# A change to a kernel

A Trainium2 kernel in raw Bass. Each change is traced through the code before it is run; then its result is given, and at the end why.

## The inputs

From the reference program:

~~~python
kernel_name = 'mk_decoder_preln_d4_seqx_r8_040d6f'
~~~

The reference program's inputs, by name, type and shape:

~~~text
x: float32 [8, 128, 128]
ctx_1024: float32 [8, 128, 128]
mask_BxS2_bf1: bool [8, 128]
L0_attn_ln_w: float32 [128]
L0_attn_ln_b: float32 [128]
L0_attn_W_in: float32 [128, 512]
L0_attn_conv_w: float32 [256, 1, 4]
L0_attn_conv_b: float32 [256]
L0_attn_W_xproj: float32 [256, 136]
L0_attn_W_dt: float32 [8, 256]
L0_attn_b_dt: float32 [256]
L0_attn_A_log: float32 [256, 64]
L0_attn_D: float32 [256]
L0_attn_W_out: float32 [256, 128]
L0_xattn_W_q: float32 [128, 128]
L0_xattn_W_kv: float32 [128, 256]
L0_xattn_W_c: float32 [128, 128]
L0_ffn_gate_weight: float32 [8, 128]
L0_ffn_w_gate: float32 [8, 64, 128]
L0_ffn_w_up: float32 [8, 64, 128]
L0_ffn_w_down: float32 [8, 128, 64]
L0_ffn_ws_gate: float32 [128, 128]
L0_ffn_ws_up: float32 [128, 128]
L0_ffn_ws_down: float32 [128, 128]
L1_attn_qkv_w: float32 [384, 128]
L1_attn_qkv_b: float32 [384]
L1_attn_proj_w: float32 [128, 128]
L1_attn_proj_b: float32 [128]
L1_attn_rel_pos_emb: float32 [255, 128]
L1_xattn_W: float32 [128, 256]
L1_xattn_b: float32 [128]
L1_ffn_Wg: float32 [128, 16]
L1_ffn_bg: float32 [16]
L1_ffn_bias: float32 [16]
L1_ffn_W1: float32 [16, 128, 256]
L1_ffn_b1: float32 [16, 256]
L1_ffn_W2: float32 [16, 256, 128]
L1_ffn_b2: float32 [16, 128]
L2_attn_wq: float32 [128, 128]
L2_attn_wk: float32 [128, 32]
L2_attn_wv: float32 [128, 32]
L2_attn_wo: float32 [128, 128]
L2_xattn_w_sim: float32 [384]
L2_xattn_b_sim: float32 [1]
L2_xattn_W_qv: float32 [512, 128]
L2_xattn_b_qv: float32 [128]
L2_ffn_ln1_w: float32 [128]
L2_ffn_ln1_b: float32 [128]
L2_ffn_ln2_w: float32 [128]
L2_ffn_ln2_b: float32 [128]
L2_ffn_Wqkv: float32 [128, 384]
L2_ffn_bqkv: float32 [384]
L2_ffn_Wo: float32 [128, 128]
L2_ffn_bo: float32 [128]
L2_ffn_gate_W: float32 [128, 8]
L2_ffn_fc1_w: float32 [8, 512, 128]
L2_ffn_fc1_b: float32 [8, 512]
L2_ffn_fc2_w: float32 [8, 128, 512]
L2_ffn_fc2_b: float32 [8, 128]
L3_attn_W_attn: float32 [128, 256]
L3_attn_b_attn: float32 [256]
L3_attn_W_k2: float32 [128, 128]
L3_attn_b_k2: float32 [128]
L3_attn_W_proj: float32 [128, 128]
L3_attn_b_proj: float32 [128]
L3_xattn_Wq: float32 [128, 128]
L3_xattn_bq: float32 [128]
L3_xattn_Wk: float32 [128, 128]
L3_xattn_bk: float32 [128]
L3_xattn_Wv: float32 [128, 128]
L3_xattn_bv: float32 [128]
L3_xattn_Wo: float32 [128, 128]
L3_xattn_bo: float32 [128]
L3_ffn_shared_up: float32 [512, 128]
L3_ffn_shared_gate: float32 [512, 128]
L3_ffn_shared_down: float32 [128, 512]
L3_ffn_routed_up: float32 [7, 512, 128]
L3_ffn_routed_gate: float32 [7, 512, 128]
L3_ffn_routed_down: float32 [7, 128, 512]
L3_ffn_router_w: float32 [7, 128]
~~~

## The kernel

This version passes the check below. Parts that the changes do not touch are left out, as marked.

~~~python
from contextlib import ExitStack
import numpy as np
import concourse.bass as bass
from concourse import mybir
F32 = mybir.dt.float32
BF16 = mybir.dt.bfloat16
U8 = mybir.dt.uint8
U32 = mybir.dt.uint32
ACT = mybir.ActivationFunctionType
ALU = mybir.AluOpType
AX = mybir.AxisListType
B, S, D = 8, 128, 128
T = B * S
HALF = 512
H, DH = 16, 8
HG = 4
NG = H // HG
# ... lines 18 to 58 left out
SMALL = [("head_mask", HG), ("causal", S), ("strict", S), ("flip", S), ("causal_flip", S), ("row1", 1), ("iota16", 16), ("iota128", 128),
# ... lines 60 to 80 left out
class Model:
    def __init__(self, nc, ctx, dram):
        self.nc, self.dram = nc, dram
        self.n_norm = self.n_attn = self.n_tail = self.n_moe = self.n_route = 0
        def sb(name, shape, dt=F32):
            return ctx.enter_context(nc.sbuf_tensor(name, shape, dt))
        def sem(name):
            return ctx.enter_context(nc.semaphore(name))
        self.X = sb("X", [S, B, D])
# ... lines 90 to 102 left out
        self.causal = lambda g, b: [(self.identb[:], bcast_mid(self.causalb[:], HG))]
        self.strict = lambda g, b: [(self.identb[:], bcast_mid(self.strictb[:], HG))]
        self.rel = sb("rel", [128, 2, D])
        self.pos_bias = sb("pos_bias", [S, H, S])
# ... lines 107 to 117 left out
        self.kh_ready, self.scored, self.maxed, self.shifted = (sem(n) for n in ("kh_ready", "scored", "maxed", "shifted"))
        self.exped, self.p_turned, self.pt_copied = sem("exped"), sem("p_turned"), sem("pt_copied")
        self.weighed, self.po_copied, self.turned_back = sem("weighed"), sem("po_copied"), sem("turned_back")
# ... lines 121 to 135 left out
        self.sb, self.sem = sb, sem
# ... lines 137 to 149 left out
def bcast_last(ap, n):
    return ap.unsqueeze(2).to_broadcast([ap.shape[0], ap.shape[1], n])
def start_stage(nc, m):
    d = m.dram
    with nc.Block() as block:
        @block.sync
        def _(sp):
            sp.dma_start(m.X[:], d["x"]).then_inc(m.loaded_x, 16)
# ... lines 158 to 187 left out
def norm_stage(nc, m, src, dst, weight=None, bias=None):
    with ExitStack() as ctx:
        norm = Norm(nc, m, ctx, src, dst, weight, bias)
        norm.emit(ctx.enter_context(nc.Block()))
class Norm:
    def __init__(self, nc, m, ctx, src, dst, weight=None, bias=None):
        n = m.n_norm
        m.n_norm += 1
        self.nc, self.m, self.n, self.src, self.dst, self.weight, self.bias = nc, m, n, src, dst, weight, bias
        self.stats = ctx.enter_context(nc.sbuf_tensor(f"stats{n}", [S, B, 6], F32))
        self.mv = ctx.enter_context(nc.sbuf_tensor(f"mv{n}", [S, B, 2], F32))
        self.ve = ctx.enter_context(nc.sbuf_tensor(f"ve{n}", [S, B], F32))
        self.rstd = ctx.enter_context(nc.sbuf_tensor(f"rstd{n}", [S, B], F32))
        self.ps = ctx.enter_context(nc.psum_tensor(f"norm_ps{n}", [D, T], F32))
    def emit(self, block, complete=None):
        nc, m, n, src, dst, ps = self.nc, self.m, self.n, self.src, self.dst, self.ps
        stats, mv, ve, rstd, weight, bias = self.stats, self.mv, self.ve, self.rstd, self.weight, self.bias
        HB = B // 2
        def copy_turned(engine, half):
            out, in_ = m.XNT[:, half * HALF:(half + 1) * HALF], ps[:, half * HALF:(half + 1) * HALF]
            if engine is nc.vector:
                if weight is None:
                    nc.vector.tensor_copy(out, in_)
                else:
                    nc.vector.tensor_scalar(out, in_, weight, bias, ALU.mult, ALU.add)
            elif weight is None:
                nc.scalar.activation(out, in_, ACT.Copy)
            else:
                nc.scalar.activation(out, in_, ACT.Identity, bias=bias, scale=weight)
        @block.vector
        def _(dve):
# ... lines 219 to 230 left out
            for b in range(B):
                if b % HB == 0:
                    dve.wait_ge(m.rstd_ready, 2 * n + b // HB + 1)
                nc.vector.tensor_scalar(dst[:, b, :], src[:, b, :], mv[:, b, 0:1], rstd[:, b:b + 1],
                                        ALU.subtract, ALU.mult).then_inc(m.normed, 1)
# ... lines 236 to 254 left out
def project(nc, m, jobs):
    with ExitStack() as ctx:
# ... lines 257 to 274 left out
        def _(act):
            for u, (j, half) in enumerate(units):
                out, weights, sources, bias, func = (*jobs[j], None)[:5]
# ... lines 278 to 282 left out
                if bias is None:
                    c = nc.scalar.activation(out, in_, func or ACT.Copy)
                else:
                    c = nc.scalar.activation(out, in_, func or ACT.Identity, bias=bias)
                c.then_inc(m.evac, 1)
def attention_inputs(nc, m, parts, v_source=None, v_weight=None, v_bias=None, turn=None, fresh=False):
# ... lines 289 to 291 left out
    with ExitStack() as ctx:
# ... lines 293 to 304 left out
        heads = lambda a: a.rearrange("p b (h d) -> p b h d", h=H)
# ... lines 306 to 323 left out
        def copy_values(half, with_bias):
            bs = slice(4 * half, 4 * half + 4)
            out, in_ = m.V[:, bs, :, 0:DH], heads(pv[:, bs, :])
            if with_bias:
                bias = v_bias.rearrange("p (h d) -> p h d", h=H).unsqueeze(1).to_broadcast([S, B // 2, H, DH])
                nc.vector.tensor_tensor(out, in_, bias, ALU.add)
            else:
                nc.scalar.activation(out, in_, ACT.Copy)
        @block.vector
        def _(dve):
            if turn:
                for u, (j, half) in enumerate(units):
# ... lines 336 to 338 left out
                    nc.vector.tensor_tensor(out, product[0], turn[0](half), ALU.mult)
                    nc.vector.tensor_tensor(swapped[u][:], product[1], turn[1](half), ALU.mult).then_inc(m.evac, 1)
# ... lines 341 to 357 left out
        def _(act):
            if not turn:
                for u, (j, half) in enumerate(units):
                    out, bias = parts[j][0][:, cols(half)], parts[j][3]
                    act.wait_ge(m.proj, base_p + u + 1)
                    nc.scalar.activation(out, ps[u % slots][0][:], ACT.Identity, bias=bias).then_inc(m.evac, 1)
            if v_source is not None and v_bias is None:
                for half in range(2):
                    act.wait_ge(m.value_done, base_v + half + 1)
                    copy_values(half, False)
def attend(nc, m, QT, KT, O, bias, beside=None):
    call = m.n_attn
    m.n_attn += 1
    U0, B0 = call * B * NG, call * B
    UNITS = B * NG
    scale = float(DH) ** -0.5
    with ExitStack() as ctx:
        sb = lambda name, shape, dt=F32: ctx.enter_context(nc.sbuf_tensor(f"{name}_a{call}", shape, dt))
        ps = lambda name, shape: ctx.enter_context(nc.psum_tensor(f"{name}{call}", shape, F32))
        KH = [sb(f"KH{i}", [D, HG, S]) for i in range(2)]
# ... lines 378 to 384 stand in the diff
        block = ctx.enter_context(nc.Block())
        ident = m.w("ident")
        @block.gpsimd
        def _(pool):
            for b in range(B):
                if beside is not None and b >= 2:
                    beside(pool, b - 2)
                if b >= 2:
                    pool.wait_ge(m.scored, U0 + (b - 1) * NG)
                nc.gpsimd.tensor_tensor(KH[b % 2][:], bcast_mid(KT[:, b * S:(b + 1) * S], HG),
                                        bcast_last(m.w("head_mask"), S), ALU.mult).then_inc(m.kh_ready, 1)
        @block.tensor
# ... lines 397 to 403 stand in the diff
                g, b = u % NG, u // NG
                rows = slice(32 * g, 32 * g + 32)
                if g == 0:
                    pe.wait_ge(m.kh_ready, B0 + b + 1)
                nc.tensor.matmul(scores[u % 4][:], QT[rows, b * S:(b + 1) * S], KH[b % 2][rows, :, :], start=False,
                                 stop=True).then_inc(m.scored, 1)
            def turn(u):
                pe.wait_ge(m.exped, U0 + u + 1)
                if u >= 2:
                    pe.wait_ge(m.pt_copied, U0 + u - 1)
                for j in range(HG):
                    t = nc.tensor.transpose(PT[u % 2][:, j, :], shifted[u % 4][:, j, :], ident)
                t.then_inc(m.p_turned, 1)
            def weigh(u):
                g, b = u % NG, u // NG
                pe.wait_ge(m.pt_copied, U0 + u + 1)
                if g == 0 and b >= 1:
                    pe.wait_ge(m.po_copied, B0 + b)
                for j in range(HG):
                    t = nc.tensor.matmul(PO[32 * j:32 * j + 32, g, :], m.V[:, b, g * HG + j, :], PTs[u % 4][:, j, :],
                                         start=True, stop=True)
                t.then_inc(m.weighed, 1)
            def turn_back(b):
# ... lines 427 to 429 left out
                for g in range(NG):
# ... lines 431 to 440 left out
            for u in range(0, UNITS, 2):
                turn(u)
                turn(u + 1)
                if u + 4 < UNITS:
                    add_bias(u + 4)
                    add_bias(u + 5)
                if u % NG == 2 and u >= NG:
                    turn_back(u // NG - 1)
                if u + 4 < UNITS:
                    score(u + 4)
                    score(u + 5)
                if u >= 2:
                    weigh(u - 2)
                    weigh(u - 1)
            weigh(UNITS - 2)
            weigh(UNITS - 1)
# ... lines 457 to 495 stand in the diff
                    act.wait_ge(m.turned_back, B0 + b - 1)
                nc.scalar.activation(POs[b % 2][:], PO[:], ACT.Copy).then_inc(m.po_copied, 1)
            m.load_table(act, ACT.Exp)
            for u in range(0, UNITS, 2):
                exp(u)
# ... lines 501 to 508 stand in the diff
    n = m.n_tail
    m.n_tail += 1
    with ExitStack() as ctx:
        OT = ctx.enter_context(nc.sbuf_tensor(f"OT{n}", [D, T], F32))
        ps = ctx.enter_context(nc.psum_tensor(f"tail_t{n}", [D, T], F32))
        py = ctx.enter_context(nc.psum_tensor(f"tail_y{n}", [S, B, D], F32))
        norm = Norm(nc, m, ctx, *(norm or (m.X, m.XN)))
        block = ctx.enter_context(nc.Block())
        base_p, base_e = m.n_proj, m.n_evac
        m.n_proj += 4
        m.n_evac += 2
        halves = [slice(0, HALF), slice(HALF, T)]
        @block.tensor
        def _(pe):
            for b in range(B):
# ... lines 524 to 533 left out
        def _(act):
            for half in range(2):
                act.wait_ge(m.proj, base_p + half + 1)
                nc.scalar.activation(OT[:, halves[half]], ps[:, halves[half]], ACT.Copy).then_inc(m.evac, 1)
        @block.vector
        def _(dve):
            if bias_row is not None:
                m.dve_steps.done(dve, nc.vector.scalar_tensor_tensor(
                    out=Y[:], in0=bcast_mid(bias_row, B), scalar=bias_times, in1=Y[:], op0=ALU.mult, op1=ALU.add))
# ... lines 543 to 548 left out
class EarlyWork:
    def __init__(self, nc, m, ctx, ps):
        self.nc, self.m, self.ps = nc, m, ps[0:H, 0:2 * S]
        self.table = ctx.enter_context(nc.sbuf_tensor("table", [128, 2, H], F32))
        self.tableT = ctx.enter_context(nc.sbuf_tensor("tableT", [H, 2 * S], F32))
        self.mask = m.O[:].rearrange("p b d -> p (b d)")
    def emit(self, block):
# ... lines 556 to 561 left out
        def _(sp):
# ... lines 563 to 565 left out
            sp.dma_start(m.pos_bias[:], bass.AP(tab.tensor, tab.offset, [[1, S], [2 * S, H], [1, S]])
                         ).then_inc(m.bias_loaded, 16)
        @block.vector
        def _(dve):
            dve.wait_ge(m.loaded_rest, 96)
            nc.vector.tensor_reduce(table[:], m.rel[:].rearrange("p c (h d) -> p c h d", h=H), AX.X,
# ... lines 572 to 580 left out
        def _(act):
            act.wait_ge(m.loaded_rest, 96)
            nc.scalar.activation(mask, m.mask8[:], ACT.Copy).then_inc(widened, 1)
            act.wait_ge(widened, 1)
            nc.scalar.activation(m.q_mask[0:1, :], mask[0:1, :], ACT.Copy)
            nc.scalar.activation(m.k_mask[0:1, :], mask[0:1, :], ACT.Copy, scale=BIG)
            act.wait_ge(turned, 1)
            nc.scalar.activation(tableT[:], ps, ACT.Copy).then_inc(copied, 1)
        @block.gpsimd
        def _(pool):
            pool.wait_ge(widened, 1)
            view = mask.rearrange("p (b s) -> p b s", b=B)
            for out, name in ((m.masked_cos, "rope0c"), (m.masked_sin, "rope0s")):
                nc.gpsimd.tensor_tensor(out[:], view, bcast_mid(m.w(name), B), ALU.mult)
            for out, name in ((m.causalb, "causal"), (m.strictb, "strict"), (m.flipb, "flip")):
                nc.gpsimd.tensor_copy(out[:], m.w(name))
def add_products(nc, m, terms, bias_row=None):
    with ExitStack() as ctx:
        py = ctx.enter_context(nc.psum_tensor(f"sum_y{m.n_proj}", [S, B, D], F32))
        norm = Norm(nc, m, ctx, m.X, m.XN)
# ... lines 601 to 611 left out
        def _(dve):
            if bias_row is not None:
                m.dve_steps.done(dve, nc.vector.tensor_tensor(m.X[:], m.X[:], bcast_mid(bias_row, B), ALU.add))
        def add(dve, half):
            dve.wait_ge(m.proj, base + half + 1)
            bs = slice(4 * half, 4 * half + 4)
            return m.dve_steps.sem, m.dve_steps.inc(
                nc.vector.tensor_tensor(m.X[:, bs, :], m.X[:, bs, :], py[:, bs, :], ALU.add))
        norm.emit(block, add)
def mamba_stage(nc, m):
    norm_stage(nc, m, m.X, m.XN)
    norm_stage(nc, m, m.XN, m.O, m.w("ln_w"), m.w("ln_b"))
    with ExitStack() as outer:
        sb = lambda name, shape, dt=F32: outer.enter_context(nc.sbuf_tensor(name, shape, dt))
# ... lines 626 to 636 left out
def mamba_inputs(nc, m, u, gate, delta, du, A, BC, y):
    with ExitStack() as ctx:
        sb = lambda name, shape, dt=F32: ctx.enter_context(nc.sbuf_tensor(name, shape, dt))
# ... lines 640 to 685 left out
        def _(act):
            for h in halves:
                for c in range(IC):
                    act.wait_ge(x_done, h * IC + c + 1)
                    nc.scalar.activation(padded[c][:, h * HB:(h + 1) * HB, TAPS - 1:],
                                         Xp[c][:].rearrange("p (b s) -> p b s", b=HB), ACT.Copy).then_inc(x_copied, 1)
# ... lines 692 to 699 left out
            for h in halves:
                act.wait_ge(dt_done, h + 1)
                nc.scalar.activation(dt_low[:, cols[h]], DTp[:], ACT.Copy).then_inc(dt_copied, 1)
# ... lines 703 to 705 left out
                nc.scalar.activation(BCf[:, cols[h]], BCp[:], ACT.Copy).then_inc(bc_copied, 1)
                for c in range(IC):
                    act.wait_ge(delta_done, h * IC + c + 1)
                    nc.scalar.activation(delta[:, c, cols[h]], Dp[c][:], ACT.Identity,
                                         bias=m.w("b_dt")[:, c:c + 1]).then_inc(delta_copied, 1)
            act.wait_ge(bc_copied, 2)
            for rows, out in ((is_b, BC[0]), (is_c, BC[1])):
                nc.scalar.activation(out[rows, :], BCf[rows, :], ACT.Copy).then_inc(high_ready, 1)
            for h in halves:
                act.wait_ge(low_ready, h + 1)
                nc.scalar.activation(e[:, :, cols[h]], low[:, :, cols[h]], ACT.Exp).then_inc(e_ready, 1)
            a = A[:].rearrange("p c n -> p (c n)")
            m.act_steps.done(act, nc.scalar.activation(a, m.w("A_log"), ACT.Exp))
            nc.scalar.activation(a, a, ACT.Copy, scale=-1.0)
# ... lines 720 to 723 left out
            nc.scalar.activation(mid[:], rest[:], ACT.Copy).then_inc(mid_ready, 1)
            act.wait_ge(u_ready, 2)
            nc.scalar.activation(y[:, 0, :], u[:, 0, :], ACT.Copy, scale=m.w("Dskip")[:, 0:1])
            act.wait_ge(mid_ready, 1)
            nc.scalar.activation(BC[0][is_c, :], mid[is_b, :], ACT.Copy)
            nc.scalar.activation(BC[1][is_b, :], mid[is_c, :], ACT.Copy)
        @block.vector
        def _(dve):
# ... lines 732 to 734 left out
            for h in halves:
                for k in range(TAPS):
                    for c in range(IC):
# ... lines 738 to 743 left out
                        if k == 0:
                            t = nc.vector.tensor_scalar(out, tap, conv_w[:, c, 0:1], m.w("conv_b")[:, c:c + 1],
                                                        ALU.mult, ALU.add)
                        else:
                            t = nc.vector.scalar_tensor_tensor(out=out, in0=tap, scalar=conv_w[:, c, k:k + 1],
                                                               in1=out, op0=ALU.mult, op1=ALU.add)
# ... lines 750 to 754 left out
            for h in halves:
                dve.wait_ge(delta_copied, (h + 1) * IC)
                nc.vector.scalar_tensor_tensor(out=at(low, h), in0=at(delta, h), scalar=-1.0, in1=at(delta, h),
                                               op0=ALU.mult, op1=ALU.min).then_inc(low_ready, 1)
# ... lines 759 to 762 left out
            for h in halves:
                dve.wait_ge(w_ready, h + 1)
                v.append(steps.inc(nc.vector.scalar_tensor_tensor(out=at(low, h), in0=at(w, h), scalar=-1.0, in1=at(e, h),
                                                                  op0=ALU.add, op1=ALU.subtract)))
            for h in halves:
                dve.wait_ge(steps.sem, v[h])
                dve.wait_ge(ln_ready, h + 1)
                v[h] = steps.inc(nc.vector.tensor_tensor(at(low, h), at(ln_w, h), at(low, h), ALU.subtract))
# ... lines 771 to 774 left out
            for h in halves:
                dve.wait_ge(delta_ready, h + 1)
                nc.vector.tensor_tensor(at(du, h), at(delta, h), at(u, h), ALU.mult)
        @block.gpsimd
        def _(pool):
            for c in range(IC):
                nc.gpsimd.memset(padded[c][:, :, 0:TAPS - 1], 0.0).then_inc(pads_ready, 1)
            nc.gpsimd.tensor_tensor(m.X[:], m.X[:], m.XN[:], ALU.add)
            pool.wait_ge(u_ready, 2)
            m.pool_steps.done(pool, nc.gpsimd.tensor_scalar(y[:, 1, :], u[:, 1, :], m.w("Dskip")[:, 1:2], None,
                                                            ALU.mult))
            for k, (rows, high) in enumerate(((is_b, BC[0]), (is_c, BC[1]))):
                pool.wait_ge(high_ready, k + 1)
                nc.gpsimd.tensor_tensor(rest[rows, :], BCf[rows, :], high[rows, :], ALU.subtract).then_inc(rest_ready, 1)
            pool.wait_ge(rest_ready, 2)
            pool.wait_ge(mid_ready, 1)
            nc.gpsimd.tensor_tensor(BC[2][:], rest[:], mid[:], ALU.subtract)
def mamba_output(nc, m, gate, y, Y):
    W_out = m.w("W_out").rearrange("p (c n) -> p c n", c=IC)
    with ExitStack() as ctx:
        py = ctx.enter_context(nc.psum_tensor("mamba_y", [S, B, D], F32))
        norm = Norm(nc, m, ctx, m.X, m.XN)
# ... lines 797 to 802 left out
        def _(dve):
            for half in range(2):
                at = slice(half * HALF, (half + 1) * HALF)
                v = m.dve_steps.inc(nc.vector.tensor_tensor(y[:, 0, at], y[:, 0, at], Y[0][:, at], ALU.add))
                nc.vector.tensor_tensor(y[:, 1, at], Y[1][:, at], gate[:, 1, at], ALU.mult).then_inc(gated, 1)
                dve.wait_ge(m.dve_steps.sem, v)
                nc.vector.tensor_tensor(y[:, 0, at], y[:, 0, at], gate[:, 0, at], ALU.mult).then_inc(gated, 1)
# ... lines 810 to 820 left out
        def add(dve, half):
            dve.wait_ge(m.proj, base + half + 1)
            bs = slice(4 * half, 4 * half + 4)
            return m.dve_steps.sem, m.dve_steps.inc(
                nc.vector.tensor_tensor(m.X[:, bs, :], m.X[:, bs, :], py[:, bs, :], ALU.add))
        norm.emit(block, add)
def scan_block(nc, m, outer, delta, du, A, BC, y, Y):
    sb = lambda name, shape, dt=F32: outer.enter_context(nc.sbuf_tensor(name, shape, dt))
# ... lines 829 to 839 left out
    fed, scanned, weighed = Ring(m.sem("fed"), 4), Ring(m.sem("scanned"), 4), Ring(m.sem("c_weighed"), 4)
# ... lines 841 to 843 left out
    with nc.Block() as block:
        @block.gpsimd
        def _(pool):
            for ring in (weighed,):
# ... lines 848 to 875 left out
    with nc.Block() as block:
        @block.tensor
        def _(pe):
# ... lines 879 to 890 left out
            with pe.Fori(0, STATE // PASS) as i:
                for k in range(PASS):
                    n, p = i * PASS + k, k % 2
                    if k != 2:
                        pe.wait_ge(weighed.sem, i * (2 * PASS) + (2 * k + 1))
# ... lines 896 to 900 left out
                    pe.wait_ge(weighed.sem, i * (2 * PASS) + (2 * k + 2))
                    add(1, p).then_inc(summed1, 1)
            pe.wait_ge(weighed.sem, 2 * STATE + weighed.depth)
# ... lines 904 to 907 left out
        def _(act):
            with act.Fori(0, STATE // PASS) as i:
                for k in range(PASS):
                    n, p = i * PASS + k, k % 2
                    for c in range(IC):
                        use = i * (2 * PASS) + (2 * k + c)
                        act.wait_ge(scanned.sem, scanned.free(use))
                        nc.scalar.activation(
                            decay[c][p][:, :, 1:S], delta[:, c, :].rearrange("p (b s) -> p b s", b=B)[:, :, 1:S],
                            ACT.Exp, scale=A[:, c, bass.ds(n, 1)]).then_inc(decayed.sem, 1)
                        if c == 0:
                            act.wait_ge(spread_c.sem, spread_c.ended(n))
                            act.wait_ge(weighed.sem, i * (2 * PASS) + (2 * k + 2))
                            nc.scalar.activation(Cs[p][:], Cp[:], ACT.Copy).then_inc(c_copied.sem, 1)
        @block.vector
        def _(dve):
            with dve.Fori(0, STATE // PASS) as i:
                for k in range(PASS):
                    n, p = i * PASS + k, k % 2
                    dve.wait_ge(spread_b.sem, spread_b.ended(n))
                    for c in range(IC):
                        use = i * (2 * PASS) + (2 * k + c)
                        dve.wait_ge(scanned.sem, scanned.ended(use) - 2)
                        nc.vector.tensor_tensor(inp[c][:], du[:, c, :], Bp[:], ALU.mult).then_inc(fed.sem, 1)
                    for c in range(IC):
# ... lines 933 to 935 left out
                        dve.wait_ge(weighed.sem, weighed.free(use))
                        nc.vector.tensor_tensor_scan(
                            h[c][p][:], decay[c][p][:].rearrange("p b s -> p (b s)"), inp[c][:], 0.0,
                            ALU.mult, ALU.add).then_inc(scanned.sem, 1)
                    if k == 1:
                        dve.wait_ge(weighed.sem, i * (2 * PASS) + (2 * k - 1 + weighed.depth))
# ... lines 942 to 944 left out
        def _(pool):
            with pool.Fori(0, STATE // PASS) as i:
                for k in range(PASS):
                    n, p = i * PASS + k, k % 2
                    pool.wait_ge(c_copied.sem, c_copied.ended(n))
                    for c in range(IC):
# ... lines 951 to 958 left out
                        nc.gpsimd.tensor_tensor(hC[c][p][:], h[c][p][:], Cs[p][:], ALU.mult).then_inc(weighed.sem, 1)
    ps_ctx.close()
class Route:
# ... lines 962 to 966 left out
        sb = lambda name, shape, dt=F32: ctx.enter_context(nc.sbuf_tensor(f"{name}_r{n}", shape, dt))
# ... lines 968 to 971 left out
    def emit(self, block):
# ... lines 973 to 987 left out
                v["shifted"] = steps.inc(nc.vector.tensor_tensor(val[:, :, 0:E], ps[:, :, 0:E], bcast_last(tmp[:], E),
                                                                 ALU.subtract))
# ... lines 990 to 1035 left out
        def _(act):
# ... lines 1037 to 1039 left out
            elif kind == "softmax_all":
                act.wait_ge(m.dve_steps.sem, v["shifted"])
# ... lines 1042 to 1046 left out
def expert_stage(nc, m, layer, routed, FC, kind, func, weights, rows=(), b2=None, gated=False, last=False,
# ... lines 1048 to 1050 left out
    E0, S0, U0, H0 = m.n_expert, 2 * m.n_expert, m.n_unit, m.n_hunit
# ... lines 1052 to 1056 left out
    F = FC * 128
    down = 2 * F if gated else F
    with ExitStack() as ctx:
        sb = lambda name, shape, dt=F32: ctx.enter_context(nc.sbuf_tensor(f"{name}_e{call}", shape, dt))
        comb = sb("comb", [S, B, EP])
        route = Route(nc, m, ctx, routed, m.w(f"{layer}_router"), kind, comb[:], rows)
        W = [sb(f"W{i}", [128, down + F + (0 if gated else FC)]) for i in range(2)]
# ... lines 1064 to 1080 left out
        def _(pe):
            with pe.Fori(0, E // 2) as i:
                def up(s):
# ... lines 1084 to 1086 left out
                    for fc in range(FC):
                        u = unit(i, s, fc)
                        pe.wait_ge(m.act_done.sem, m.act_done.free(u + U0))
# ... lines 1090 to 1097 left out
                def to_down(s):
# ... lines 1099 to 1102 left out
                    else:
                        pe.wait_ge(m.act_done.sem, m.act_done.ended(last + U0))
# ... lines 1105 to 1114 left out
        def _(act):
            with act.Fori(0, E // 2) as i:
# ... lines 1117 to 1119 left out
                for s in range(4):
                    for fc in range(FC):
                        u = unit(i, s, fc)
                        act.wait_ge(m.up_done.sem, m.up_done.ended(u + U0))
# ... lines 1124 to 1126 left out
                        else:
                            if fc == 0:
                                act.wait_ge(m.y_done.sem, m.y_done.free(i * 4 + (S0 + s)))
                            t = nc.scalar.activation(hid[s % 2][:, fc, :], G[fc % 2][:], func,
                                                     bias=W[s // 2][:, down + F + fc:down + F + fc + 1])
                        t.then_inc(m.act_done.sem, 1)
        if residual is not None:
            residual_added = m.sem("residual_added")
            @block.gpsimd
            def _(pool):
                nc.gpsimd.tensor_tensor(m.X[:], m.X[:], residual[:], ALU.add).then_inc(residual_added, 1)
        @block.vector
        def _(dve):
            if residual is not None:
                dve.wait_ge(residual_added, 1)
            with dve.Fori(0, E // 2) as i:
                def gate(s):
                    for fc in range(FC):
# ... lines 1145 to 1147 left out
                        dve.wait_ge(m.act_done.sem, m.act_done.ended(u + U0))
                        nc.vector.tensor_tensor(hid[s % 2][:, fc, :], silu[fc % 2][:], U[fc % 2][:],
                                                ALU.mult).then_inc(m.h_done.sem, 1)
                def add(s):
# ... lines 1152 to 1154 left out
                    for b in range(B // 2):
                        x = m.X[:, (s % 2) * (B // 2) + b, :]
                        at = i * 2 + ((s % 2) * (B // 2) + b) * EP + s // 2
                        nc.vector.scalar_tensor_tensor(
                            out=x, in0=Y[s % 2][:, b, :], scalar=comb[:].rearrange("p b e -> p (b e)")[:, bass.ds(at, 1)],
                            in1=x, op0=ALU.mult, op1=ALU.add).then_inc(m.added.sem, 1)
# ... lines 1161 to 1167 left out
        if b2 is not None:
# ... lines 1169 to 1173 left out
            def _(pe):
# ... lines 1175 to 1179 left out
                pe.wait_ge(m.act_done.sem, m.act_done.ended(2 * E * FC - 1 + U0))
# ... lines 1181 to 1188 left out
            def _(act):
                for half in range(2):
                    act.wait_ge(m.comb_turned, k + half + 1)
                    cols = slice(half * HALF, (half + 1) * HALF)
                    nc.scalar.activation(combT[:, cols], norm.ps[0:EP, cols], ACT.Copy).then_inc(m.comb_copied, 1)
# ... lines 1194 to 1201 left out
def ffn0_stage(nc, m):
# ... lines 1203 to 1206 left out
    with ExitStack() as ctx:
        sb = lambda name, shape, dt=F32: ctx.enter_context(nc.sbuf_tensor(f"{name}_f0", shape, dt))
# ... lines 1209 to 1213 left out
        with ExitStack() as inner:
            psum = lambda name: [inner.enter_context(nc.psum_tensor(f"{name}_f0_{i}", [128, HALF], F32))
                                 for i in range(2)]
            G, U, P = psum("G"), psum("U"), psum("P")
# ... lines 1218 to 1247 left out
            def _(act):
                for u, (c, half) in enumerate(units):
                    act.wait_ge(m.proj, base_p + u + 1)
                    nc.scalar.activation(hid[:, c, cols(half)], G[u % 2][:], ACT.Silu)
                    nc.scalar.activation(up[:, c, cols(half)], U[u % 2][:], ACT.Copy).then_inc(m.evac, 1)
            @block.gpsimd
            def _(pool):
                for u, (c, half) in enumerate(units):
                    pool.wait_ge(m.evac, base_e + u + 1)
                    x = hid[:, c, cols(half)]
                    nc.gpsimd.tensor_tensor(x, x, up[:, c, cols(half)], ALU.mult).then_inc(hid_ready, 1)
            @block.vector
            def _(dve):
# ... lines 1261 to 1267 left out
                for u, (c, half) in enumerate(spreads):
# ... lines 1269 to 1271 left out
                    nc.vector.tensor_tensor(x, x, P[u % 2][:], ALU.mult).then_inc(spread_used, 1)
        add_products(nc, m, [((lambda b, c=c: hid[:, c, b * S:(b + 1) * S]), wd[:, at(c)]) for c in range(C)])
def cross_attention0(nc, m):
    m.V = m.sb("V", [S, B, H, 32])
    m.pos_parts = [m.sb(f"pos_part{k}", [S, H, S], BF16) for k in range(3)]
    with ExitStack() as ctx:
        sb = lambda name, shape, dt=F32: ctx.enter_context(nc.sbuf_tensor(f"{name}_x0", shape, dt))
# ... lines 1279 to 1285 left out
        def split_bias(pool, k):
            if k == 0:
                pool.wait_ge(m.bias_loaded, 16)
                m.pool_steps.done(pool, nc.gpsimd.tensor_scalar(m.pos_bias[:], m.pos_bias[:], float(DH) ** 0.5, None,
                                                                ALU.mult))
                m.pool_steps.done(pool, nc.gpsimd.tensor_tensor(m.pos_bias[:], m.pos_bias[:],
                                                                bcast_mid(m.w("causal_flip"), H), ALU.add))
            elif k < 4:
                part = m.pos_parts[k - 1]
                m.pool_steps.done(pool, nc.gpsimd.tensor_copy(part[:], m.pos_bias[:]))
                if k < 3:
                    m.pool_steps.done(pool, nc.gpsimd.tensor_tensor(m.pos_bias[:], m.pos_bias[:], part[:],
                                                                    ALU.subtract))
        attend(nc, m, QT, KT, m.O, bias=hidden, beside=split_bias)
    out_project(nc, m, m.O, m.w("L0x_o"))
def attention1(nc, m):
    with ExitStack() as ctx:
        sb = lambda name, shape, dt=F32: ctx.enter_context(nc.sbuf_tensor(f"{name}_a1", shape, dt))
# ... lines 1304 to 1306 left out
        attend(nc, m, QT, KT, m.O,
               bias=lambda g, b: [(m.flipb[:], part[:, g * HG:(g + 1) * HG, :]) for part in m.pos_parts])
# ... lines 1309 to 1316 left out
def attention2(nc, m):
    with ExitStack() as ctx:
        sb = lambda name, shape, dt=F32: ctx.enter_context(nc.sbuf_tensor(f"{name}_a2", shape, dt))
# ... lines 1320 to 1323 left out
        attend(nc, m, QT, KT, m.O, bias=m.causal)
    out_project(nc, m, m.O, m.w("L2a_o"))
def bidirectional2(nc, m):
    with ExitStack() as outer:
        sb = lambda name, shape, dt=F32: outer.enter_context(nc.sbuf_tensor(f"{name}_x2", shape, dt))
        hw, P, PTs = sb("hw", [D, T]), sb("P", [S, B, S]), sb("PTs", [S, T])
        F2, F3, F4 = (sb(name, [D, T]) for name in ("F2", "F3", "F4"))
        top, total, best = sb("top", [S, B]), sb("total", [S, B]), sb("best", [S, B])
# ... lines 1332 to 1335 left out
        with ExitStack() as ctx:
# ... lines 1337 to 1342 left out
            with nc.Block() as block:
                @block.vector
                def _(dve):
                    v["hw"] = steps.inc(nc.vector.tensor_scalar(hw[:], m.XNT[:], m.w("L2x_w3"), m.w("L2x_w2"),
                                                                ALU.mult, ALU.add))
                    dve.wait_ge(m.proj, base_p + 1)
                    steps.done(dve, nc.vector.tensor_reduce(top[:], sim[:], AX.X, ALU.max))
                    v["shift"] = steps.inc(nc.vector.tensor_tensor(P[:], sim[:], bcast_last(top[:], S), ALU.subtract))
                    steps.done(dve, nc.vector.tensor_tensor(best[:], top[:], small[:, 0:B], ALU.add))
                    v["best"] = steps.inc(nc.vector.tensor_scalar(best[:], best[:], m.row("L2x_bsim"), None, ALU.add))
                    dve.wait_ge(m.proj, base_p + 2)
                    steps.done(dve, nc.vector.tensor_reduce(btop[:], small[0:B, 128:256], AX.X, ALU.max))
                    v["bshift"] = steps.inc(nc.vector.tensor_scalar(batt[:], small[0:B, 128:256], btop[:], None,
                                                                    ALU.subtract))
                    dve.wait_ge(m.evac, base_e + 2)
                    steps.done(dve, nc.vector.tensor_reduce(total[:], P[:], AX.X, ALU.add))
                    steps.done(dve, nc.vector.reciprocal(total[:], total[:]))
                    steps.done(dve, nc.vector.tensor_tensor(P[:], P[:], bcast_last(total[:], S), ALU.mult))
                    steps.done(dve, nc.vector.tensor_reduce(btotal[:], batt[:], AX.X, ALU.add))
                    steps.done(dve, nc.vector.reciprocal(btotal[:], btotal[:]))
                    nc.vector.tensor_scalar(batt[:], batt[:], btotal[:], None, ALU.mult)
# ... lines 1364 to 1376 left out
                def _(act):
                    act.wait_ge(steps.sem, v["shift"])
                    nc.scalar.activation(P[:], P[:], ACT.Exp).then_inc(m.evac, 1)
                    act.wait_ge(steps.sem, v["bshift"])
                    nc.scalar.activation(batt[:], batt[:], ACT.Exp).then_inc(m.evac, 1)
        with ExitStack() as ctx:
# ... lines 1383 to 1388 left out
            with nc.Block() as block:
                @block.tensor
                def _(pe):
# ... lines 1392 to 1401 left out
                    for b in range(B):
                        if b % 4 == 0:
                            pe.wait_ge(m.evac, base_e + 2 + b // 4)
                        t = nc.tensor.matmul(hat[:, b * S:(b + 1) * S], m.CTOK[:, b, :], PTs[:, b * S:(b + 1) * S],
# ... lines 1406 to 1409 left out
                def _(act):
                    act.wait_ge(m.proj, base_p + 1)
                    nc.scalar.activation(battT[:], small[:, 0:B], ACT.Copy).then_inc(m.evac, 1)
                    for half in range(2):
                        act.wait_ge(m.proj, base_p + 2 + half)
                        nc.scalar.activation(PTs[:, halves[half]], pt[:, halves[half]], ACT.Copy).then_inc(m.evac, 1)
                    for half in range(2):
                        act.wait_ge(m.proj, base_p + 5 + half)
                        nc.scalar.activation(F2[:, halves[half]], hat[:, halves[half]], ACT.Copy).then_inc(m.evac, 1)
                @block.vector
                def _(dve):
                    dve.wait_ge(m.proj, base_p + 4)
                    steps.done(dve, nc.vector.tensor_copy(hc[:], small[:, 128:128 + B]))
                    nc.vector.tensor_tensor(F4[:].rearrange("p (b s) -> p b s", b=B),
                                            m.XNT[:].rearrange("p (b s) -> p b s", b=B), bcast_last(hc[:], S), ALU.mult)
                    for half in range(2):
                        dve.wait_ge(m.evac, base_e + 4 + half)
                        nc.vector.tensor_tensor(F3[:, halves[half]], m.XNT[:, halves[half]], F2[:, halves[half]],
                                                ALU.mult)
# ... lines 1429 to 1431 left out
def block2(nc, m):
    norm_stage(nc, m, m.XN, m.O, m.w("L2n1_w"), m.w("L2n1_b"))
    with ExitStack() as ctx:
        sb = lambda name, shape, dt=F32: ctx.enter_context(nc.sbuf_tensor(f"{name}_b2", shape, dt))
# ... lines 1436 to 1438 left out
        attend(nc, m, QT, KT, m.O, bias=m.causal)
# ... lines 1440 to 1443 left out
def attention3(nc, m):
    with ExitStack() as ctx:
        sb = lambda name, shape, dt=F32: ctx.enter_context(nc.sbuf_tensor(f"{name}_a3", shape, dt))
# ... lines 1447 to 1450 left out
        attend(nc, m, QT, KT, m.O, bias=m.causal)
        with ExitStack() as inner:
# ... lines 1453 to 1455 left out
            with nc.Block() as block:
# ... lines 1457 to 1462 left out
                def _(dve):
                    dve.wait_ge(m.proj, base + 1)
                    v4 = lambda a: a.rearrange("p b (h d) -> p b h d", h=H)
                    for b in range(B):
                        heads = lambda a: a[0:S - 1, b, :].rearrange("p (h d) -> p h d", h=H)
                        nc.vector.tensor_tensor(m.V[0:S - 1, b, :, 0:DH], heads(later), heads(m.O), ALU.subtract)
        attend(nc, m, QT, K2T, O2, bias=m.strict)
        with nc.Block() as block:
            @block.vector
            def _(dve):
                nc.vector.scalar_tensor_tensor(out=m.O[:], in0=O2[:], scalar=m.w("row1"), in1=m.O[:], op0=ALU.mult,
                                               op1=ALU.add)
    out_project(nc, m, m.O, m.w("L3a_o"), m.row("L3a_bo"), bias_times=2.0)
def autocorrelation3(nc, m):
    steps = m.dve_steps
    TOP = 4
    with ExitStack() as outer:
        sb = lambda name, shape, dt=F32: outer.enter_context(nc.sbuf_tensor(f"{name}_x3", shape, dt))
        fq, fq_swapped, fk, fv = (sb(name, [S, T]) for name in ("fq", "fq_swapped", "fk", "fv"))
        same, swapped = sb("same", [S, T]), sb("swapped", [S, T])
        sums, sums_swapped = sb("sums", [S, B * H]), sb("sums_swapped", [S, B * H])
# ... lines 1484 to 1494 left out
        with nc.Block() as block:
            @block.vector
            def _(dve):
                tt = lambda out, a, b, op: steps.inc(nc.vector.tensor_tensor(out, a, b, op))
                heads = lambda a: a[:].rearrange("p (g d) -> p g d", d=DH)
                v1 = tt(same[:], fq[:], fk[:], ALU.mult)
                v2 = tt(swapped[:], fq_swapped[:], fk[:], ALU.mult)
                dve.wait_ge(steps.sem, v1)
                v["sums"] = steps.inc(nc.vector.tensor_reduce(sums[:], heads(same), AX.X, ALU.add))
                dve.wait_ge(steps.sem, v2)
                v["sums"] = steps.inc(nc.vector.tensor_reduce(sums_swapped[:], heads(swapped), AX.X, ALU.add))
# ... lines 1506 to 1508 left out
                v["shift"] = steps.inc(nc.vector.tensor_scalar(wt[:], best[:, 0:TOP], best[:, 0:1], None, ALU.subtract))
# ... lines 1510 to 1512 left out
                steps.done(dve, nc.vector.tensor_reduce(one[:], wt[:], AX.X, ALU.add))
                steps.done(dve, nc.vector.reciprocal(one[:], one[:]))
                steps.done(dve, nc.vector.tensor_scalar(wt[:], wt[:], one[:], None, ALU.mult))
                for k in range(TOP):
                    out = wvec if k == 0 else wtmp
                    steps.done(dve, nc.vector.tensor_scalar(out[:], m.w("iota128"), indexf[:, k:k + 1], wt[:, k:k + 1],
                                                            ALU.is_equal, ALU.mult))
# ... lines 1520 to 1525 left out
                tt(heads(same), heads(fv), bcast_last(pw[:, 128:256], DH), ALU.mult)
                tt(heads(swapped), heads(fv), bcast_last(pw[:, 256:384], DH), ALU.mult)
# ... lines 1528 to 1538 left out
            def _(act):
                m.load_table(act, ACT.Exp)
                act.wait_ge(steps.sem, v["shift"])
                nc.scalar.activation(wt[:], wt[:], ACT.Exp).then_inc(m.evac, 2)
# ... lines 1543 to 1546 left out
def autocorrelation_inputs(nc, m, transforms):
    with ExitStack() as ctx:
# ... lines 1549 to 1589 left out
        def _(act):
            for u, (k, w, x, half) in enumerate(units):
                act.wait_ge(m.proj, base_p + u + 1)
                nc.scalar.activation(transforms[k][:, cols(half)], pt[u % 4][:], ACT.Copy).then_inc(m.evac, 1)
def ffn3_stage(nc, m):
    expert_stage(nc, m, "L3f", 7, 4, "softmax_all", ACT.Silu, m.dram["L3f_w"], gated=True, last=True)
def build(nc, dram, stages):
    with ExitStack() as ctx:
# ... lines 1598 to 1602 left out
        with nc.Block() as block:
            @block.sync
            def _(sp):
                if stages < 3:
                    sp.wait_ge(m.bias_loaded, 16)
                sp.dma_start(dram["out"], m.X[:]).then_inc(m.stored, 16)
# ... lines 1609 to 1618 left out
def host_arrays(i):
    def chunks(a, width):
        return a.reshape(-1, 128, width).transpose(1, 0, 2).reshape(128, -1)
    a = {}
    a["ident"] = np.eye(128, dtype=np.float32)
    a["ln_w"], a["ln_b"] = (i[f"L0_attn_{n}"].reshape(128, 1) for n in ("ln_w", "ln_b"))
    a["W_in"] = i["L0_attn_W_in"]
    a["conv_w"] = chunks(i["L0_attn_conv_w"].reshape(INNER, TAPS), TAPS)
    a["conv_b"] = chunks(i["L0_attn_conv_b"].reshape(INNER, 1), 1)
    a["W_xproj"] = chunks(i["L0_attn_W_xproj"], RANK + 2 * STATE)
    a["W_dt"] = i["L0_attn_W_dt"]
    a["b_dt"] = chunks(i["L0_attn_b_dt"].reshape(INNER, 1), 1)
    a["A_log"] = chunks(i["L0_attn_A_log"], STATE)
    a["Dskip"] = chunks(i["L0_attn_D"].reshape(INNER, 1), 1)
    a["W_out"] = chunks(i["L0_attn_W_out"], D)
    p, t = np.arange(128), np.arange(S)
    a["head_mask"] = (p[:, None] // DH % HG == np.arange(HG)).astype(np.float32)
# ... lines 1636 to 1641 stand in the diff
    w0 = (1.0 / 10000.0 ** (np.arange(1, DH + 1, 2, dtype=np.float32) / DH)).astype(np.float32)
    ang0 = np.arange(1, S + 1, dtype=np.float32)[:, None] * w0
    d = p % DH
    a["rope0c"] = np.cos(ang0).T[d // 2]
    a["rope0s"] = np.sin(ang0).T[d // 2] * np.where(d % 2, 1, -1)[:, None]
    w2 = (1.0 / 10000.0 ** (np.arange(DH // 2, dtype=np.float32) / (DH // 2))).astype(np.float32)
    ang2 = np.arange(S, dtype=np.float32)[:, None] * w2
    a["rope2c"] = np.cos(ang2).T[d % 4]
    a["rope2s"] = np.sin(ang2).T[d % 4] * np.where(d < 4, -1, 1)[:, None]
    f = np.arange(FREQ)
    theta = 2 * np.pi * (t[:, None] * f % S) / S
    inner = slice(1, FREQ - 1)
    cos, sin = np.cos(theta), np.sin(theta)
    sin[:, 0] = sin[:, FREQ - 1] = 0.0
    a["dft"] = np.concatenate([cos, sin[:, inner]], axis=1)
# ... lines 1657 to 1681 left out
    kv = p // DH % HG * DH + d
# ... lines 1683 to 1720 left out
def kernel(**inputs):
# ... lines 1722 to 1737 left out
    dram["rel_table"] = nc.dram_tensor("rel_table", [H, 2 * S], F32, kind="Internal").ap()
# ... lines 1739 to 1742 left out
~~~

## The check

Each version is built for the chip and then run in the instruction-level simulator with its race detector on. The run must end, and the outputs must be finite and agree with the reference within bounds. A version can fail by a data race, a semaphore race, a deadlock, NaN or inf, wrong values, a read of memory that it has not written, or a refusal by the build. The simulator fills memory that was never written with NaN and refuses most reads of bytes that still belong to an earlier tile.

## Change 1, to the kernel above

~~~diff
--- before.py
+++ after.py
@@ -378,7 +378,7 @@
         shifted = [sb(f"shifted{i}", [S, HG, S]) for i in range(4)]
         PTs = [sb(f"PTs{i}", [S, HG, S]) for i in range(4)]
         POs = [sb(f"POs{i}", [128, NG, S]) for i in range(2)]
-        nmax, rsum = sb("nmax", [S, 4, HG]), sb("rsum", [S, 2, H])
+        top, nmax, rsum = sb("top", [S, 4, HG]), sb("nmax", [S, 4, HG]), sb("rsum", [S, 2, H])
         scores = [ps(f"scores{i}_", [S, HG, S]) for i in range(4)]
         PT = [ps(f"PT{i}_", [S, HG, S]) for i in range(2)]
         PO, back = ps("PO", [128, NG, S]), ps("back", [S, NG, 128])
@@ -397,7 +397,7 @@
         def _(pe):
             def add_bias(u):
                 if u >= 4:
-                    pe.wait_ge(m.shifted, U0 + u - 3)
+                    pe.wait_ge(m.exped, U0 + u - 3)
                 for k, (w, x) in enumerate(bias(u % NG, u // NG)):
                     nc.tensor.matmul(scores[u % 4][:], w, x, start=(k == 0), stop=False)
             def score(u):
@@ -457,39 +457,49 @@
             turn_back(B - 1)
         @block.vector
         def _(dve):
-            def top(u):
+            def highest(u):
                 dve.wait_ge(m.scored, U0 + u + 1)
-                nc.vector.tensor_reduce(nmax[:, u % 4, :], scores[u % 4][:], AX.X, ALU.max).then_inc(m.maxed, 1)
-            def shift(u):
+                nc.vector.tensor_reduce(top[:, u % 4, :], scores[u % 4][:], AX.X, ALU.max).then_inc(m.maxed, 1)
+            def negate(u):
                 if u >= 4:
-                    dve.wait_ge(m.p_turned, U0 + u - 3)
+                    dve.wait_ge(m.exped, U0 + u - 3)
                 dve.wait_ge(m.maxed, U0 + u + 1)
-                nc.vector.tensor_tensor(shifted[u % 4][:], scores[u % 4][:], bcast_last(nmax[:, u % 4, :], S),
-                                        ALU.subtract).then_inc(m.shifted, 1)
+                nc.vector.tensor_scalar(nmax[:, u % 4, :], top[:, u % 4, :], -scale, None,
+                                        ALU.mult).then_inc(m.shifted, 1)
+            def copy(u):
+                dve.wait_ge(m.p_turned, U0 + u + 1)
+                if u >= 4:
+                    dve.wait_ge(m.weighed, U0 + u - 3)
+                nc.vector.tensor_copy(PTs[u % 4][:], PT[u % 2][:]).then_inc(m.pt_copied, 1)
             def normalise(b):
                 dve.wait_ge(m.turned_back, B0 + b + 1)
                 po = back[:].rearrange("p g (j e) -> p (g j) e", j=HG)
                 m.dve_steps.done(dve, nc.vector.reciprocal(rsum[:, b % 2, :], po[:, :, DH]))
                 nc.vector.tensor_tensor(O[:, b, :].rearrange("p (h d) -> p h d", h=H), po[:, :, 0:DH],
                                         bcast_last(rsum[:, b % 2, :], DH), ALU.mult).then_inc(m.out_done, 1)
-            top(0)
-            for u in range(UNITS):
-                if u + 1 < UNITS:
-                    top(u + 1)
-                shift(u)
-                if u % NG == NG - 1 and u > NG:
+            for u in range(4):
+                highest(u)
+                negate(u)
+            for u in range(0, UNITS, 2):
+                copy(u)
+                copy(u + 1)
+                for k in (u + 4, u + 5):
+                    if k < UNITS:
+                        highest(k)
+                        negate(k)
+                if u % NG == 2 and u > NG:
                     normalise(u // NG - 1)
             normalise(B - 1)
         @block.scalar
         def _(act):
             def exp(u):
+                if u >= 4:
+                    act.wait_ge(m.p_turned, U0 + u - 3)
                 act.wait_ge(m.shifted, U0 + u + 1)
-                nc.scalar.activation(shifted[u % 4][:], shifted[u % 4][:], ACT.Exp, scale=scale).then_inc(m.exped, 1)
-            def copy(u):
-                act.wait_ge(m.p_turned, U0 + u + 1)
-                if u >= 4:
-                    act.wait_ge(m.weighed, U0 + u - 3)
-                nc.scalar.activation(PTs[u % 4][:], PT[u % 2][:], ACT.Copy).then_inc(m.pt_copied, 1)
+                for j in range(HG):
+                    t = nc.scalar.activation(shifted[u % 4][:, j, :], scores[u % 4][:, j, :], ACT.Exp, scale=scale,
+                                             bias=nmax[:, u % 4, j:j + 1])
+                t.then_inc(m.exped, 1)
             def evacuate(b):
                 act.wait_ge(m.weighed, U0 + (b + 1) * NG)
                 if b >= 2:
@@ -501,8 +511,6 @@
                 exp(u + 1)
                 if u % NG == 2 and u >= NG:
                     evacuate(u // NG - 1)
-                copy(u)
-                copy(u + 1)
             evacuate(B - 1)
 def out_project(nc, m, O, weight, bias_row=None, bias_times=1.0, target=None, norm=None):
     Y = m.X if target is None else target
@@ -1636,6 +1644,7 @@
     a["causal"] = np.where(t[None, :] > t[:, None], NEG, 0.0).astype(np.float32)
     a["flip"], a["causal_flip"] = a["ident"][::-1], a["causal"][::-1]
     a["strict"] = np.where(t[None, :] >= t[:, None], NEG, 0.0).astype(np.float32)
+    a["strict"][0, 0] = 0.0
     a["row1"] = (t[:, None] > 0).astype(np.float32)
     a["iota16"] = np.tile(np.arange(16, dtype=np.float32), (128, 1))
     a["iota128"] = np.tile(np.arange(128, dtype=np.float32), (128, 1))
~~~

### Trace

**1. The diff, hunk by hunk.**
- Allocation: `top` [S, 4, HG] is added, 64 bytes a partition; `nmax` keeps its shape.
- `add_bias`: the wait before overwriting `scores[u % 4]` moves from `m.shifted` to `m.exped`.
- VectorE: `top(u)` becomes `highest(u)`, `shift(u)` becomes `negate(u)` (writes only `nmax`), `copy(u)` (PT to PTs) arrives, and loop order changes.
- ScalarE: `exp(u)` reads `scores` in PSUM with a per-row bias, four instructions a unit; `copy` leaves.
- Host: `a["strict"][0, 0] = 0.0`.

**2. Banks and space.** `scores`, `PT`, `PO` and `back` are each 4·128·4 = 2048 bytes, one bank: 4 + 2 + 1 + 1 = 8, unchanged. SBUF grows by 64 bytes; the total cannot be formed from the printed lines.

**3. Operands and names.** `top` is now a tensor, and every old call `top(...)` is replaced by `highest`. The reduction reads one PSUM tensor and writes SBUF. `tensor_scalar` works on SBUF with immediate `-scale`. The activation takes PSUM input and `bias=nmax[:, u % 4, j:j + 1]`, a [128, 1] SBUF operand, which the Trainium skill's ScalarE page allows. `copy` reads one PSUM input and writes fp32 SBUF. All legal.

**4. Can PE overwrite `scores` while someone reads it?** Bank 0, units 0 and 4. Unit 0's readers are `highest(0)` and the four `exp(0)` instructions. `highest(0)` raises `maxed` to 1, `negate(0)` waits for that and raises `shifted` to 1, and `exp(0)` waits `shifted >= 1`, so VectorE and ScalarE never read the bank together. `add_bias(4)` waits `exped >= U0 + 1`, raised by the last of four activations. ScalarE's queue is strict FIFO by the PSUM page, and all four stream the same [128, 128] shape, so that last increment stands behind the earlier three. For unit 31, `add_bias(31)` waits `exped >= 28`, which is `exp(27)`. The bank is closed in both directions.

**5. `top` and `nmax` reuse.** Does `highest(4)` overwrite `top[:, 0]` before `negate(0)` has read it? `highest(4)` waits `scored >= 5`; `score(4)` follows `add_bias(4)` on PE, which waited for `exp(0)`, which waited for `shifted` from `negate(0)`. That chain orders them. The read after write within VectorE has `dve.wait_ge(m.maxed, U0 + u + 1)`. `nmax[:, 0]` is rewritten by `negate(4)` only after `exped >= 1`. ScalarE gets its bias through `shifted`.

**6. `shifted` buffers.** `exp(4)` writes `shifted[0]` after `p_turned >= 1`, so `turn(0)`, whose last transpose increments, has read it; PE matmuls finish in program order. `turn(u)` reads after `exped >= u + 1`. There is no longer a read of `shifted` before its write, since VectorE does not use it.

**7. PT and PTs with the copy on VectorE.** `copy(u)` waits `p_turned >= u + 1`, and from unit 4 `weighed >= u - 3`. `turn(2)` waits `pt_copied >= 1`, so PE does not write `PT[0]` while `copy(0)` reads it. `weigh(u)` waits `pt_copied >= u + 1`. In the printed body `pt_copied` has VectorE as its only incrementer, `exped` ScalarE, `shifted` and `maxed` VectorE: no wait can be met by another engine's increments.

**8. Does any queue order deadlock?** The PE prologue (left out, within 431 to 440) must score units 0 to 3, since the loop starts at `score(u + 4)`.
- u = 0: VectorE has `shifted` = 4; ScalarE runs `exp(0)`, `exp(1)`; PE turns 0 and 1, then `add_bias(4)` and `(5)` need `exped` 1 and 2, then scores 4 and 5. VectorE copies 0 and 1, then does `highest(4)`, `negate(4)` and unit 5.
- u = 2: ScalarE needs `shifted` 3 and 4, already there. PE turns 2 and 3 after copies 0 and 1, scores 6 and 7, weighs 0 and 1.
- u = 4: `exp(4)` needs `shifted` 5 and `p_turned` 1. `copy(4)` needs `weighed` 1, given at PE u = 2. PE weighs 2 and 3.
- u = 6: `exp(6)`, `exp(7)`, then `evacuate(0)` needs `weighed` 4, given at PE u = 4. PE's `turn_back(0)` comes before `score(10)`; it can proceed on the evacuated `POs`. VectorE's `highest(10)` waits for that score, then `normalise(0)` runs. `turn_back(0)` is the first, so needs no earlier normalise.

**9. Later trips.** At u = 10, `turn_back(1)` may reuse `back` only after `normalise(0)`, which VectorE issued at its u = 6, before its u = 10 work. Its exact wait is in lines 427 to 429, left out. At u = 30, `copy(31)` needs `weighed` 28, from `weigh(27)` at PE u = 28. `evacuate(6)` needs 28 as well. The tail runs `weigh(30)`, `weigh(31)`, `evacuate(7)` (`weighed` 32), `turn_back(7)`, `normalise(7)`. Nothing closes a cycle. KH still waits on `scored`, unchanged.

**10. Arithmetic of the new exponent.** Previously exp(scale·(x − top)); now exp(scale·x − round(scale·top)). The rounding of the bias is common to a row and head, so it multiplies the numerator and the ones-column sum `po[:, :, DH]` alike and cancels. The danger is a row whose maximum is itself a huge mask value: the residue of scale·NEG against its rounded negative could be vast, giving inf or a zero sum.

**11. Which rows could have that?** `causal` masks t' > t, so row 0 keeps its diagonal; `causal_flip` under `flip` is the same matrix. `strict` masks t' >= t, so row 0 was wholly NEG, but `a["strict"][0, 0] = 0.0` leaves key 0 free. That changes row 0 of `O2`, which `attention3` multiplies by `row1`, 0 at t = 0; the value stays finite, so the result is unaffected.

**12. The `hidden` mask.** Its body is in left-out lines, as is `BIG`. What prints is `q_mask` = mask and `k_mask` = mask·BIG in row 0, with `masked_cos` and `masked_sin` also carrying the mask. If that product is the whole bias, allowed pairs get +BIG, and a masked query has zeros throughout, whose bias is zero. In that case x on the allowed rows would already carry a rounding step of BIG's size, and the multiply would add an error of the same order. Whether that stays within bounds depends on BIG; nothing printed shows a failure.

**13. Weighing.** The riskiest new access is ScalarE reading `scores` in PSUM, closed by `pe.wait_ge(m.exped, U0 + u - 3)` and the `shifted` wait. Residual doubt sits with the size of `BIG` (wrong values or NaN in layer 0). The forecast is a pass.

Verdict before the run: it passes the check (chance of passing: 85 in 100).

### Result

The version passed the check. It also gave the right result on a Trainium2 chip.

## Why change 1 passed

A near version produced NaN or inf:

~~~text
NonfiniteError: dt.float32@scores0_5_set:[[512, 128], [1, 128]]_acted has 128 nonfinite elements, 0.78125%
~~~

From that version to this one:

~~~diff
--- before.py
+++ after.py
@@ -1645,4 +1645,5 @@
     a["flip"], a["causal_flip"] = a["ident"][::-1], a["causal"][::-1]
     a["strict"] = np.where(t[None, :] >= t[:, None], NEG, 0.0).astype(np.float32)
+    a["strict"][0, 0] = 0.0
     a["row1"] = (t[:, None] > 0).astype(np.float32)
     a["iota16"] = np.tile(np.arange(16, dtype=np.float32), (128, 1))
~~~

The new `nc.scalar.activation(shifted[u % 4][:, j, :], scores[u % 4][:, j, :], ACT.Exp, scale=scale,` with `bias=nmax[:, u % 4, j:j + 1]` adds a separately rounded `-scale` × maximum. The ScalarE page says scale and bias apply as one fused multiply-add with a single rounding, so at the maximum the exponent is the rounding error of that product, not an exact zero. The old `ALU.subtract` removed the unscaled maximum first, which protected a fully masked row.

That error is harmless at ordinary magnitudes and common to a row, so the softmax division cancels it. It is dangerous where a row's maximum is itself `NEG`. In `strict`, `t[None, :] >= t[:, None]` masks all of row 0. `a["strict"][0, 0] = 0.0` gives that row a maximum that is not `NEG`; `m.w("row1")` is 0 at t = 0, so its result is discarded, but only a finite value times zero is zero.

The near version lacks just that line. Its message reports 128 nonfinite of 128 × 128 elements, 0.78125%: as many as one row of one head's slice holds. `scores0_5` is likely the sixth attend call, the `bias=m.strict` one, row 0; the message does not name the row. `NEG` is not printed, so the overflow is likely, not computed.

The trace in hindsight. Steps 10 and 11 decided it: the huge-mask residue, then the row freed by `a["strict"][0, 0] = 0.0` and discarded by `row1`. The near run bears out the residue, and the pass bears out the freed row.

Step 6 is false in "There is no longer a read of `shifted` before its write": the old VectorE `shift(u)` wrote `shifted` before the exponential read it, so no such read existed.

Step 8 rests on a left-out prologue, step 9 on the left-out wait in `turn_back`, and step 12 guesses at the body of `hidden` and `BIG`. The pass settles those doubts for the check's inputs; the right result on the chip settles the same run there.

To carry over. When a softmax change moves the max subtraction from unscaled scores into the bias of a scaled exponential, look for rows whose every entry is a huge mask value, since the rounded bias no longer cancels exactly. If such a row is later multiplied by zero, it must still be finite.
